# A change to a kernel

A Trainium2 kernel in raw Bass. Each change is traced through the code before it is run; then its result is given, and at the end why.

## The inputs

The reference program's inputs, by name, type and shape:

~~~text
x: float32 [3125, 128]
src: int32 [103125]
dst: int32 [103125]
L0_gnn_Wl1: float32 [128, 128]
L0_gnn_bl1: float32 [128]
L0_gnn_Wr1: float32 [128, 128]
L0_gnn_Wl2: float32 [128, 128]
L0_gnn_bl2: float32 [128]
L0_gnn_Wr2: float32 [128, 128]
L1_gnn_W_self: float32 [128, 128]
L1_gnn_b_self: float32 [128]
L1_gnn_W_neigh: float32 [128, 128]
L1_gnn_b_neigh: float32 [128]
L2_gnn_W_neigh1: float32 [128, 128]
L2_gnn_W_self1: float32 [128, 128]
L2_gnn_b_self1: float32 [128]
L2_gnn_W_neigh2: float32 [128, 128]
L2_gnn_W_self2: float32 [128, 128]
L2_gnn_b_self2: float32 [128]
L2_gnn_W_neigh3: float32 [128, 128]
L2_gnn_W_self3: float32 [128, 128]
L2_gnn_b_self3: float32 [128]
L3_gnn_Wq: float32 [128, 128]
L3_gnn_bq: float32 [128]
L3_gnn_Wk: float32 [128, 128]
L3_gnn_bk: float32 [128]
L3_gnn_Wv: float32 [128, 128]
L3_gnn_bv: float32 [128]
L3_gnn_Wo: float32 [128, 128]
L3_gnn_bo: float32 [128]
L3_gnn_gamma1: float32 [128]
L3_gnn_beta1: float32 [128]
L3_gnn_gamma2: float32 [128]
L3_gnn_beta2: float32 [128]
~~~

## The kernel

This version passes the check below. Parts that the changes do not touch are left out, as marked.

~~~python
from contextlib import ExitStack
import concourse.bass as bass
from concourse import mybir
F32 = mybir.dt.float32
BF16 = mybir.dt.bfloat16
I32 = mybir.dt.int32
ALU = mybir.AluOpType
ACT = mybir.ActivationFunctionType
AX = mybir.AxisListType
ENG = mybir.EngineType
P = 128
N = 3125
E = 103125
D = 128
H = 8
DH = D // H
# ... lines 17 to 25 left out
GC = 4
GS = 6
GE = GC * GS * P
NG = -(-E // GE)
# ... lines 30 to 57 left out
class Num:
    def __init__(self, c, k=None, m=2):
        self.c, self.k, self.m = c, k, m
    def __add__(self, n):
        return Num(self.c + n, self.k, self.m)
    def __sub__(self, n):
        return self + -n
    def value(self, scale=1):
        return self.c * scale if self.k is None else self.k * (self.m * scale) + self.c * scale
    def slot(self, n=2):
        return self.c % n
    def count(self, engine, sem, held=None):
        if self.c > 0:
            engine.wait_ge(sem, self.value())
            if held is not None:
                engine.sem_inc(held, 1)
    def landed(self, engine, sems, held=None):
        if self.c >= 0:
            n = len(sems)
            turn = (self.c // n + 1) * 16
            engine.wait_ge(sems[self.slot(n)], turn if self.k is None else self.k * (self.m // n * 16) + turn)
            if held is not None:
                engine.sem_inc(held, 1)
class Chain:
    def __init__(self, engine, sem):
        self.engine, self.sem, self.steps, self.turned = engine, sem, 0, 0
# ... lines 84 to 87 left out
    def wait(self, number):
        self.engine.wait_ge(self.sem, self.turned + number)
    def settle(self):
        self.engine.wait_ge(self.sem, self.turned + self.steps)
    def step(self, ins):
        self.start(ins)
        self.settle()
    def loop(self, turns, per_turn, body):
        start = self.steps
        with self.engine.Fori(0, turns) as k:
            self.turned = k * per_turn
            body(k)
            assert self.steps - start == per_turn, (self.steps - start, per_turn)
        self.turned = 0
# ... lines 102 to 104 left out
        before = chain.steps
# ... lines 106 to 114 left out
        before = chain.steps
# ... lines 116 to 130 left out
def rows(tensor, dt):
    return tensor[bass.ds(dt.value(P), P), :]
ALL = tuple(range(PASSES))
def program(nc, t):
    with ExitStack() as ctx:
# ... lines 136 to 151 left out
        v.bases = ctx.enter_context(nc.sbuf_tensor("group_bases", [1, LEAD + NG + 4], I32))
        v.iota = ctx.enter_context(nc.sbuf_tensor("iota_f", [P, P], F32))
        v.first_index = ctx.enter_context(nc.sbuf_tensor("first_index", [P, (GS - 1) * GC], I32))
        v.lane = ctx.enter_context(nc.sbuf_tensor("lane_f", [P, 1], F32))
# ... lines 156 to 166 left out
    def __init__(self, whole, start=0):
        self.whole, self.at = whole, start
# ... lines 169 to 179 left out
def phase(nc, stack, tag="", clear=False):
    handles = []
    def sb(name, shape, dt=F32):
        return stack.enter_context(nc.sbuf_tensor(name + tag, shape, dt))
    def ps(name, n):
        return [stack.enter_context(nc.psum_tensor(f"{name}{i}{tag}", [P, 512], F32)) for i in range(n)]
    def sem(name):
        if not clear:
            return stack.enter_context(nc.semaphore(name + tag))
# ... lines 189 to 196 left out
def build_counts(nc, t, v, counts):
# ... lines 198 to 200 left out
    with ExitStack() as ctx:
        sb, ps, sem = phase(nc, ctx, "_build", clear=True)
# ... lines 203 to 216 left out
        one, zero = sb("one", [P, 1]), sb("zero", [P, 1])
# ... lines 218 to 240 left out
        base_row = sb("group_first", [1, LEAD + NG + 4], I32)
        gap = sb("gap", [1, NG])
# ... lines 243 to 247 left out
        consts, start_ready, keys_ready = sem("consts"), sem("start_ready"), sem("keys_ready")
# ... lines 249 to 257 left out
        held = sem("held")
        block = ctx.enter_context(nc.Block())
        @block.sync
        def _(sp):
# ... lines 262 to 279 left out
            sp.dma_start(v.first_index[:, :], t["src_cols"][:, 0:(GS - 1) * GC]).then_inc(first_in, 16)
# ... lines 281 to 283 left out
        def _(pool):
# ... lines 285 to 288 left out
            chain.step(nc.gpsimd.tensor_copy(iota_wide[:, :, :], iota_b[:, :].unsqueeze(2).to_broadcast([P, KW, 4])))
            nc.gpsimd.memset(one[:, :], 1.0).then_inc(consts, 1)
# ... lines 291 to 299 left out
            def make_lanes():
                chain.step(nc.gpsimd.iota(v.iota[:, :].bitcast(I32), [[1, P]], base=0, channel_multiplier=0))
                chain.step(nc.gpsimd.tensor_copy(v.iota[:, :], v.iota[:, :].bitcast(I32)))
                chain.step(nc.gpsimd.iota(v.lane[:, :].bitcast(I32), [[1, 1]], base=0, channel_multiplier=1))
                chain.step(nc.gpsimd.tensor_copy(v.lane[:, :], v.lane[:, :].bitcast(I32)))
# ... lines 305 to 317 left out
            def differences(g):
                g.count(pool, right_ready)
                (g - 1).count(pool, left_ready)
                lows = low_b[:, 0:2 * STREAM].rearrange("p (h m) -> p h m", h=2)[:, :, bass.ds(g.value(GB), BY_POOL)]
                nc.gpsimd.tensor_tensor(square[:, g.slot(), :, :].rearrange("p (h c) n -> p h c n", h=2)[:, :, 0:BY_POOL, :],
                                        place.unsqueeze(1).unsqueeze(1).to_broadcast([P, 2, BY_POOL, P]),
                                        lows.unsqueeze(3).to_broadcast([P, 2, BY_POOL, P]), ALU.subtract).then_inc(diff_ready, 1)
# ... lines 325 to 333 left out
        def _(dve):
# ... lines 335 to 347 left out
            nc.vector.tensor_tensor(row_rel[:, :, :], dst_rows[:, :, :], row_base[:, :].unsqueeze(2).to_broadcast([P, CR, P]),
                                    ALU.subtract).then_inc(rel_ready, 1)
            nc.vector.tensor_tensor(col_rel[:, :], dst_cols[:, :], col_base[:, :], ALU.subtract).then_inc(rel_ready, 1)
            chain.step(nc.vector.tensor_tensor(gap[:, :], v.bases[:, LEAD + 1:LEAD + NG + 1], v.bases[:, LEAD:LEAD + NG], ALU.subtract))
            chain.step(nc.vector.tensor_reduce(gap_flag[:, 0:1], gap[:, :], AX.X, ALU.max))
            chain.step(nc.vector.tensor_scalar(gap_flag[:, 0:1], gap_flag[:, 0:1], float(P), None, ALU.is_gt))
            chain.step(nc.vector.tensor_scalar(gap_flag[:, 1:2], v.bases[:, LEAD + NG - 1:LEAD + NG], float(LASTBASE), None, ALU.is_lt))
# ... lines 355 to 364 left out
            dve.wait_ge(consts, 1)
# ... lines 366 to 369 left out
            chain.step(nc.vector.scalar_tensor_tensor(more, far, float(PAD_DST - 1), here, ALU.min, ALU.is_equal))
# ... lines 371 to 383 left out
            def sides(g):
                keys = key_b[:, 0:2 * STREAM].rearrange("p (h m) -> p h m", h=2)[:, :, bass.ds(g.value(GB), GB)]
                nc.vector.tensor_tensor(right[:, g.slot(), :, :, :], iota_wide[:, :, :].unsqueeze(1).to_broadcast([P, 2, KW, 4]),
                                        keys.unsqueeze(2).to_broadcast([P, 2, KW, 4]), ALU.is_equal).then_inc(right_ready, 1)
# ... lines 388 to 418 left out
        def _(act):
            act.wait_ge(zero_ready, 1)
            nc.scalar.activation(zeros_act, zero[:, :].to_broadcast([P, ends[3] - ends[2]]), ACT.Copy).then_inc(act_zeroed, 1)
            act.wait_ge(consts, 1)
            act.wait_ge(keys_ready, 1)
            def two_squares(g):
                (g - 1).count(act, left_ready)
                both = square[:, g.slot(), :, :].rearrange("p (h c) n -> p h (c n)", h=2)
                for h in range(2):
                    chunk = bass.ds(g.value(GB) + h * STREAM + BY_POOL, 1)
                    nc.scalar.activation(both[:, h, BY_POOL * P:GB * P], place, ACT.Square, bias=low[:, chunk],
                                         scale=-1.0).then_inc(squares_ready, 1)
            def other_squares(g):
                both = square[:, g.slot(), :, :].rearrange("p (h c) n -> p h (c n)", h=2)
                (g + 1).count(act, diff_ready)
                nc.scalar.activation(both[:, :, 0:BY_POOL * P], both[:, :, 0:BY_POOL * P], ACT.Square).then_inc(squares_ready, 1)
            def one_hot(g):
                act.wait_ge(squares_ready, g.value(3) + 3)
                if g.c > 1:
                    act.wait_ge(mm_done, (g - 1).value(GB))
                nc.scalar.activation(left[g.slot()][:, :, :], square[:, g.slot(), :, :], ACT.Relu, bias=one[:, :],
                                     scale=-1.0).then_inc(left_ready, 1)
            def step(g):
                two_squares(g + 1)
                one_hot(g)
                other_squares(g + 1)
# ... lines 445 to 454 left out
        def _(pe):
            def turn(k, flag=False):
                for j in range(UB // GB):
                    g = Num(j, k, UB // GB)
                    pe.wait_ge(right_ready, g.value() + 1)
# ... lines 460 to 476 left out
def dense_layers(nc, t, v, counts, by_edge=False):
    RING = 4
    with ExitStack() as ctx:
        sb, ps, sem = phase(nc, ctx, "_by_edge" if by_edge else "", clear=by_edge)
# ... lines 481 to 488 left out
        bias = [sb("bias_even", [P, 2 * D]), sb("bias_odd", [P, D])]
        inv = sb("inv_count", [P, NT])
        one = sb("one_f", [P, 1])
# ... lines 492 to 511 left out
        consts = sem("pass_consts")
# ... lines 513 to 523 left out
        held = sem("held")
# ... lines 525 to 536 left out
        def sync_passes(sp, passes):
            def load_weights(p):
                for n, name in enumerate(WEIGHTS[p]):
                    sp.dma_start(weights[p % 2][:, n * D:n * D + D], t[name]).then_inc(w_in[p % 2], 16)
                for n, name in enumerate(BIASES[p]):
                    sp.dma_start(bias[p % 2][:, n * D:n * D + D], t[name].partition_broadcast(P)).then_inc(w_in[p % 2], 16)
            def load(p, dt):
                n = nth(ALL, p, dt)
                if p:
                    k = nth(S_IN, p, dt)
                    (k - 1).count(sp, out_ready, held)
                    nth(ALL, p - 1, dt).landed(sp, s_st, held)
                    sp.dma_start(s_in[:, k.slot(), :], rows(v.s[(p - 1) % 2], dt)).then_inc(s_ld[k.slot()], 16)
                if p in X_IN:
                    (n - (RING - 1)).count(sp, h_ready, held)
                    if p:
                        (nth(X_OUT, p, dt) - RING).landed(sp, x_st, held)
                    if p > 2:
                        nth(X_OUT, {3: 2, 6: 3}[p], dt).landed(sp, x_st, held)
# ... lines 556 to 608 left out
                def step(dt):
                    first = dt.k is None and dt.c == 0
                    if not (p == 0 and dt.k is None and dt.c < 2):
                        load_next(p, dt)
                    if p and first:
                        sp.wait_ge(d_done, NT * p)
                        sp.wait_ge(s_ready, NT * p)
                        if p < 6:
                            load_weights(p + 1)
                    stage(lambda d: store_x(p, d), dt, LAG[p][0] + 1)
                    stage(lambda d: store_h(p, d), dt, LAG[p][1] + 1)
                    stage(lambda d: store(p, d), dt, min(LAG[p][3] + 2, PEELED - 1))
                    stage(lambda d: store_queries(p, d), dt, PEELED - 1)
# ... lines 622 to 624 left out
            for sem_, n in ((s_st, nth(ALL, 6, Num(NT - 1))), (x_st, nth(X_OUT, 6, Num(NT - 1))), (h_st, Num(NT - 1)),
                            (q_st, Num(NT - 1))):
                for back in range(len(sem_)):
                    (n - back).landed(sp, sem_, held)
        def pool_passes(pool, passes):
            chain = pool_chain
            if 0 in passes:
                chain.step(nc.gpsimd.memset(y3[0][:, :, YW:YW + 2], 1.0))
                chain.step(nc.gpsimd.memset(one[:, :], 1.0))
                chain.step(nc.gpsimd.memset(root[:, :], 0.5))
                nc.gpsimd.memset(inv_root[:, :], -0.5).then_inc(consts, 1)
                pool.wait_ge(consts, 1)
            if by_edge:
                chain.step(nc.gpsimd.memset(z_in[:, :, :], 0.0))
                nc.gpsimd.memset(one[:, :], 1.0).then_inc(z_zeroed, 1)
# ... lines 640 to 662 left out
            def self_term(p, dt):
# ... lines 664 to 667 left out
                (n - 2).landed(pool, s_st)
                nc.gpsimd.tensor_tensor(s_out[:, n.slot(), 0:D], ys[:, n.slot(), D:2 * D], bias[p % 2][:, 0:D],
                                        ALU.add).then_inc(s_ready, 1)
            for p in passes:
                if p:
                    weights_landed(pool, p)
                if p == 2:
                    nc.gpsimd.tensor_tensor(bias[0][:, 0:D], bias[0][:, 0:D], bias[0][:, D:2 * D], ALU.add).then_inc(bias_summed, 1)
                    pool.wait_ge(bias_summed, 1)
                def step(dt):
                    new_x, norm, _, last = LAG[p]
                    if p < 6:
                        stage(lambda d: self_term(p, d), dt, last + 1)
                    stage(lambda d: h_norm(p, d), dt, norm)
                    stage(lambda d: deviation(p, d), dt, new_x)
                    stage(lambda d: sum_norm(p, d), dt, 0)
                over_tiles(chain, step, LAG[p][3] + 1)
        def tensor_passes(pe, passes):
            chain = pe_chain
            pe.wait_ge(consts, 1)
# ... lines 688 to 710 left out
            def product(p, dt, source):
                width = YW + 1 if p == 1 else YW
                return nc.tensor.matmul(bank(p, dt)[:, 0:width], counts[:, bass.ds(dt.value(P) + source * NA, P)],
                                        y3[(p - 1) % 2][:, source, 0:width], start=source == 0, stop=source == NT - 1)
            def source_for_first_tiles(d):
                (d + 1).count(pe, y_ready)
                for n in range(AHEAD):
                    nc.tensor.matmul(z_bank[n][:, 0:YW + 1], counts[:, bass.ds(d.value(NA) + n * P, P)],
                                     y3[0][:, bass.ds(d.value(), 1), 0:YW + 1].rearrange("p a d -> p (a d)"),
# ... lines 720 to 778 left out
                def step(dt):
                    if p and (dt.k is not None or dt.c < NT):
                        neighbour_sum(p, dt)
                        return
                    filling = dt.k is None and NT <= dt.c and 0 < p < 6 and not by_edge
                    if filling and dt.c == NT:
                        begin(p + 1, FILL[p][0])
                    stage(lambda d: transpose(p, d), dt, TURNED[p])
                    if filling:
                        begin(p + 1, FILL[p][1])
                    stage(lambda d: products(p, d), dt, TURNED[p])
                    if filling:
                        begin(p + 1, FILL[p][2])
                    if p == 0 and not by_edge:
                        stage(source_for_first_tiles, dt, PEELED - 1)
# ... lines 794 to 796 left out
        def scalar_passes(act, passes):
            chain = act_chain
            act.wait_ge(consts, 1)
            if 0 in passes and not by_edge:
                chain.step(nc.scalar.activation(stat[:, 0, LOG1:LOG1 + 1], one[:, :], ACT.Ln))
            def col(n, i):
                return stat[:, n.slot(RING), i:i + 1]
            def turned(p, dt):
# ... lines 805 to 808 left out
            def second(p, dt):
                n = nth(ALL, p, dt)
                if p < 6:
# ... lines 812 to 814 left out
                    nc.scalar.activation(y3[p % 2][:, bass.ds(dt.value(), 1), 0:D].rearrange("p a d -> p (a d)"),
                                         d_bank[n.slot()][:, 0:D], ACT.Copy)
                    nc.scalar.activation(ys[:, n.slot(), :], d_bank[n.slot()][:, 0:2 * D], ACT.Copy).then_inc(ys_ready, 1)
            def query_part(p, dt):
                if p == 6:
# ... lines 820 to 822 left out
                    else:
                        (dt - 2).landed(act, q_st)
                    nc.scalar.activation(q_part[:, dt.slot(), 0:D], qkv[:, dt.slot(), 2 * D:3 * D], ACT.Copy,
                                         scale=float(DH) ** -0.5).then_inc(part_ready, 1)
            def sum_squares(p, dt):
                n = nth(ALL, p, dt)
                if p in NORMED:
                    k = nth(S_IN, p, dt)
                    (k + 1).count(act, out_ready)
                    nc.scalar.activation(junk[:, :], out[:, n.slot(), :], ACT.Square, accum_out=col(n, SS)).then_inc(ss_ready, 1)
# ... lines 833 to 838 left out
            def next_h(p, dt):
                n = nth(ALL, p, dt)
                (n - 1).count(act, t_done)
                if p == 6:
                    (dt - 2).landed(act, h_st)
# ... lines 844 to 846 left out
                if p == 1:
                    (nth(NORMED, p, dt) + 1).count(act, power_ready)
                    nc.scalar.activation(h_out, out[:, n.slot(), :], ACT.Relu, scale=col(n, FAC)).then_inc(h_ready, 1)
                if p in (4, 5):
                    (nth(S_IN, p, dt) + 1).count(act, out_ready)
                    nc.scalar.activation(h_out, out[:, n.slot(), :], ACT.Relu).then_inc(h_ready, 1)
                if p in X_IN:
# ... lines 854 to 856 left out
                    ins = nc.scalar.activation(plain[:, n.slot(), :] if p == 2 else h_out, x_now, ACT.Relu, bias=col(n, NB),
                                               scale=col(n, RSTD))
                    if p != 2:
                        ins.then_inc(h_ready, 1)
                    else:
                        chain.step(ins)
                        nc.scalar.activation(junk[:, :], plain[:, n.slot(), :], ACT.Square, accum_out=col(n, SS2)).then_inc(ss2_ready, 1)
                        (dt + 1).count(act, ss2_ready)
            def logs(p, dt):
                n = nth(ALL, p, dt)
                if p == 2:
                    (nth(SCALED, p, dt) + 1).count(act, clip_ready)
                    chain.step(nc.scalar.activation(col(n, LOG1), col(n, CLIP), ACT.Ln, bias=one[:, :]))
                    nc.scalar.activation(col(n, LOG2), col(n, CLIP), ACT.Ln, bias=one[:, :], scale=-1.0).then_inc(fn_ready, 1)
            def log_map(p, dt):
                n = nth(ALL, p, dt)
                h_out = h[:, n.slot(), :]
                if p == 2:
                    (dt + 1).count(act, fac_ready)
                    nc.scalar.activation(h_out, plain[:, n.slot(), :], ACT.Copy, scale=col(n, FAC)).then_inc(h_ready, 1)
            for p in passes:
                def step(dt):
                    new_x, norm, log, last = LAG[p]
                    if p in (0, 1, 6):
                        stage(lambda d: turned(p, d), dt, TURNED[p])
                    stage(lambda d: log_map(p, d), dt, log)
                    if norm:
                        stage(lambda d: next_h(p, d), dt, norm)
                    stage(lambda d: tanh(p, d), dt, new_x)
                    if p not in (0, 1, 6):
                        stage(lambda d: turned(p, d), dt, TURNED[p])
                    stage(lambda d: second(p, d), dt, last)
                    stage(lambda d: sum_squares(p, d), dt, 0)
                    stage(lambda d: logs(p, d), dt, norm)
                    if p == 6:
                        stage(lambda d: query_part(p, d), dt, last + 2)
                    if not norm:
                        stage(lambda d: next_h(p, d), dt, norm)
                over_tiles(chain, step, LAG[p][3] + 2 * (p == 6))
        def vector_passes(dve, passes):
# ... lines 897 to 899 left out
            def new_out(p, dt):
                n = nth(ALL, p, dt)
                this = out[:, n.slot(), :]
                if p:
# ... lines 904 to 907 left out
                    inv_now = inv[:, bass.ds(dt.value(), 1)]
# ... lines 909 to 914 left out
                    k.landed(dve, s_ld)
# ... lines 916 to 919 left out
            def new_x(p, dt):
# ... lines 921 to 926 left out
                if p:
# ... lines 928 to 937 left out
                    k.landed(dve, x_ld)
# ... lines 939 to 943 left out
                else:
                    k.landed(dve, x_ld)
                chain.step(nc.vector.bn_stats(stat[:, n.slot(RING), BN], x_now))
                dve.sem_inc(held, 1)
# ... lines 948 to 967 left out
            def second(p, dt):
                n = nth(ALL, p, dt)
                nth(ALL, p, dt).count(dve, y_ready)
                if p < 6:
                    part = [y3[p % 2][:, bass.ds(dt.value(), 1), i * D:i * D + D].rearrange("p a d -> p (a d)") for i in range(PARTS)]
# ... lines 973 to 981 left out
            def biased(p, dt):
                n = nth(ALL, p, dt)
                (n + 1).count(dve, d_done)
                (n - 2).landed(dve, s_st)
                if by_edge:
                    (dt - 2).landed(dve, q_st)
                chain.step(nc.vector.tensor_tensor(qkv[:, dt.slot(), 0:2 * D], d_bank[n.slot()][:, 0:2 * D], bias[p % 2][:, :], ALU.add))
                nc.vector.tensor_tensor(qkv[:, dt.slot(), 2 * D:3 * D], d_bank[n.slot()][:, 2 * D:3 * D], bq, ALU.add).then_inc(qkv_ready, 1)
            def input_step(dt):
                last = LAG[0][3] + 1
                if exists(dt, 0):
                    dt.landed(dve, x_ld)
                    seen = chain.start(nc.vector.bn_stats(stat[:, dt.slot(RING), BN], x_in[:, dt.slot(RING), :]))
                if exists(dt, last):
                    split = dt - last
                    parts = [y3[0][:, bass.ds(split.value(), 1), i * D:i * D + D].rearrange("p a d -> p (a d)") for i in range(PARTS)]
# ... lines 998 to 1000 left out
                if exists(dt, 0):
                    chain.wait(seen)
                    dve.sem_inc(held, 1)
# ... lines 1004 to 1015 left out
                def step(dt):
                    if p == 0:
                        input_step(dt)
                        return
                    x, norm, log, last = LAG[p]
                    stage(lambda d: log_factor(p, d), dt, log)
                    if norm > x:
                        stage(lambda d: norm_bias(p, d), dt, norm)
                    if x:
                        stage(lambda d: new_x(p, d), dt, x)
                    stage(lambda d: new_out(p, d), dt, 0)
                    stage(lambda d: log_argument(p, d), dt, norm)
                    if not x:
                        stage(lambda d: new_x(p, d), dt, x)
                    stage(lambda d: second(p, d), dt, last + 1 + 2 * (p == 6))
                    if p == 6:
                        stage(lambda d: biased(p, d), dt, last + 1)
# ... lines 1033 to 1047 left out
def attention(nc, t, v, counts):
    RG = GS
    LEAD_OF_GATHERS = 3
    PAIR = 2 * GS
    WIDE = GC * P
    BN, MV, LOG, RSTD = slice(0, 6), slice(6, 8), 8, 9
    with ExitStack() as ctx:
        room = Room(counts)
        sb, ps, sem = phase(nc, ctx)
        rows_kv = room.take("rows_kv", [P, RG, GC, 2 * D])
        rel_wide = room.take("rel_wide", [P, 2, GE], BF16)
        spread = room.take("spread", [P, 2, GE], BF16)
# ... lines 1060 to 1067 left out
        n2, n2T = room.take("n2", [P, D]), room.take("n2T", [P, D])
        out_sum, res = room.take("out_sum", [P, D]), room.take("res", [P, 2, D])
        src_cols = sb("a_src", [P, NC], I32)
        index = sb("a_index", [P, RG, GC], I32)
        score, clipped = sb("a_score", [P, 2, GC * H]), sb("a_clipped", [P, 2, GC * H])
        first_wide = sb("a_first", [P, LEAD + NG + 4], I32)
# ... lines 1074 to 1079 stand in the diff
        gamma1, beta1 = sb("a_gamma1", [P, D]), sb("a_beta1", [P, D])
        gamma2, beta2 = sb("a_gamma2", [P, 1]), sb("a_beta2", [P, 1])
        bo, ones_row = sb("a_bo", [1, D]), sb("a_ones", [1, P])
        q_bank, acc_bank, p_bank = ps("aq_bank", 2), ps("acc_bank", 2), ps("ap_bank", 2)
        eye = sb("a_eye", [P, P], BF16)
        (t_bank,), (c_bank,) = ps("at_bank", 1), ps("ac_bank", 1)
        src_ld, cols_ld, w_ld = sem("a_src_ld"), sem("a_cols_ld"), sem("a_w_ld")
        wide_ld, q_ld, h_ld, x_ld = ([sem(f"{n}{i}") for i in range(2)] for n in ("a_wide_ld", "a_q_ld", "a_h_ld", "a_x_ld"))
        out_st = sem("a_out_st")
        gathered = [sem(f"a_gathered{i}") for i in range(RG)]
        consts = sem("a_consts")
        index_ready, spread_ready, shift_ready = sem("a_index"), sem("a_spread"), sem("a_shift")
        q_done, prod_done, sum_done, clip_done, exp_done = (sem(f"a_{n}") for n in ("q_done", "prod", "sum", "clip", "exp"))
        pick_done, msg_done, agg_done, acc_done, total_ready = (sem(f"a_{n}") for n in ("pick", "msg", "agg", "acc", "total"))
        turned, eye_ready = sem("a_turned"), sem("a_eye_ready")
# ... lines 1095 to 1097 left out
        held = sem("a_held")
        block = ctx.enter_context(nc.Block())
        def steps_from(i, k=None):
            return Num(i, k, PAIR), Num(i // GS, k, 2), i % GS
        def sub(s):
            return s.k is not None or 0 <= s.c < NS
        def group(g):
            return g.k is not None or 0 <= g.c < NG
        def by_power(g):
            return g.k is None and g.c >= NG - 2
        def over_steps(step, chain=None, per_turn=0):
            for i in range(PAIR):
                step(*steps_from(i))
            def turn(k):
                for i in range(PAIR):
                    step(*steps_from(PAIR + i, k))
            turns = NG // 2 - 2
            if chain is None:
                return turn, turns
            chain.loop(turns, per_turn, turn)
        def tail(step):
            for i in range(PAIR * (NG // 2 - 1), PAIR * (NG // 2) + GS + 3):
                step(*steps_from(i))
        @block.sync
        def _(sp):
# ... lines 1123 to 1130 left out
            def load_wide(g):
                (g - 1).count(sp, spread_ready, held)
                sp.dma_start(rel_wide[:, g.slot(), :], v.rel_rows[bass.ds(g.value(GE), GE)].partition_broadcast(P)).then_inc(
                    wide_ld[g.slot()], 16)
            def load_queries(g, base):
                if g.c >= 2:
                    sp.wait_ge(q_done, (g - 1).value(GS))
                    sp.sem_inc(held, 1)
                sp.dma_start(queries[:, g.slot(), :], v.query_parts[bass.ds(base, P), :]).then_inc(q_ld[g.slot()], 16)
            def load_h(g, base):
                (g - 1).count(sp, h1_ready, held)
                sp.dma_start(h_in[:, g.slot(), :], v.h[bass.ds(base, P), :]).then_inc(h_ld[g.slot()], 16)
            def load_x(g, base):
                (g - 1).count(sp, res_ready, held)
                sp.dma_start(x_in[:, g.slot(), :], v.x[2][bass.ds(base, P), :]).then_inc(x_ld[g.slot()], 16)
            def store(g, base):
                (g + 1).count(sp, res_ready, held)
                if g.c >= 1:
                    sp.wait_ge(out_st, g.value(16))
                    sp.sem_inc(held, 1)
                sp.dma_start(t["out"][bass.ds(base, P), :], res[:, g.slot(), :]).then_inc(out_st, 16)
            def turn(g, regs, i):
                if group(g + 1):
                    load_wide(g + 1)
                    load_queries(g + 1, regs[i + 3])
                if group(g):
                    load_h(g, regs[i + 2])
                if group(g - 2):
                    store(g - 2, regs[i])
                if group(g):
                    load_x(g, regs[i + 2])
            regs = bases(0)
            load_wide(Num(0))
            load_queries(Num(0), regs[2])
            sp.dma_start(wo[:, :], t["L3_gnn_Wo"]).then_inc(w_ld, 16)
            sp.dma_start(bo[:, :], t["L3_gnn_bo"].rearrange("(a n) -> a n", a=1)).then_inc(w_ld, 16)
            sp.dma_start(gamma1[:, :], t["L3_gnn_gamma1"].partition_broadcast(P)).then_inc(w_ld, 16)
            sp.dma_start(beta1[:, :], t["L3_gnn_beta1"].partition_broadcast(P)).then_inc(w_ld, 16)
            sp.dma_start(gamma2[:, :], t["L3_gnn_gamma2"].rearrange("(p a) -> p a", a=1)).then_inc(w_ld, 16)
# ... lines 1170 to 1172 left out
            with sp.Fori(0, NG // 2 - 2) as k:
                regs = bases(1, k)
                for i in range(2):
                    turn(Num(2 + i, k, 2), regs, i)
            for p in range(NG // 2 - 1, NG // 2 + 1):
                regs = bases(p)
                for i in range(2):
                    turn(Num(2 * p + i), regs, i)
            sp.wait_ge(out_st, NG * 16)
        @block.gpsimd
        def _(pool):
# ... lines 1184 to 1189 stand in the diff
                    (s - (RG - 1)).count(pool, msg_done, held)
                    (s - (LEAD_OF_GATHERS - 1)).count(pool, prod_done, held)
                    preloaded = s.k is None and s.c < RG - 1
                    for c in range(GC):
                        column = v.first_index[:, s.c * GC + c:s.c * GC + c + 1] if preloaded else index[:, j, c:c + 1]
                        nc.gpsimd.indirect_dma_start(rows_kv[:, j, c, :], None, v.kv,
                                                     bass.IndirectOffsetOnAxis(column, 0)).then_inc(gathered[j], 16)
            turn, turns = over_steps(step)
# ... lines 1198 to 1202 left out
            for g in range(NG - 2, NG):
# ... lines 1204 to 1206 left out
                    nc.gpsimd.tensor_tensor(stat[:, i, RSTD:RSTD + 1], stat[:, i, LOG:LOG + 1], inv_root[:, :],
                                            ALU.pow).then_inc(ready, 1)
        @block.scalar
        def _(act):
            chain = Chain(act, act_steps)
# ... lines 1212 to 1218 stand in the diff
                chain.step(nc.scalar.activation(stat[:, i, LOG:LOG + 1], stat[:, i, MV.start + 1:MV.stop], ACT.Ln, bias=eps[:, :]))
                nc.scalar.activation(stat[:, i, RSTD:RSTD + 1], stat[:, i, LOG:LOG + 1], ACT.Exp, scale=-0.5).then_inc(ready, 1)
            def step(s, g, j):
                if sub(s):
                    (s + 1).count(act, clip_done)
                    (s - 2).count(act, agg_done)
                    nc.scalar.activation(msg[:, s.slot(3), :, D:TW], clipped[:, s.slot(), :].rearrange("p (c h) -> p c h", c=GC),
                                         ACT.Exp).then_inc(exp_done, 1)
                if sub(s):
                    (s + 1).count(act, turned)
                    nc.scalar.activation(pick[:, s.slot(3), :, :], p_bank[s.slot()][:, :].rearrange("p (c n) -> p c n", c=GC),
# ... lines 1230 to 1235 stand in the diff
                    (g1 + 1).count(act, acc_done)
                    (g1 - 1).count(act, h1_ready)
                    nc.scalar.activation(total[:, g1.slot(), :], acc_bank[g1.slot()][:, 0:TW], ACT.Copy).then_inc(total_ready, 1)
                if j == 0 and group(g2):
                    (g2 + 1).count(act, t_done)
                    g2.count(act, c_done)
                    nc.scalar.activation(n2T[:, :], t_bank[:, 0:P], ACT.Identity, bias=beta2[:, :], scale=gamma2[:, :]).then_inc(n2T_ready, 1)
                if j == 3 and group(g1) and not by_power(g1):
# ... lines 1244 to 1250 stand in the diff
            pe.wait_ge(consts, 3)
            pe.wait_ge(eye_ready, 1)
            pe.wait_ge(w_ld, 96)
            def step(s, g, j):
                if sub(s):
                    if j == 0:
                        (g + 1).count(pe, spread_ready)
                        g.landed(pe, q_ld)
                    (s - 1).count(pe, prod_done)
                    for c in range(GC):
                        for i in range(PARTS):
                            ins = nc.tensor.matmul(q_bank[s.slot()][:, c * P:c * P + P],
                                                   spread[:, g.slot(), (j * GC + c) * P:(j * GC + c) * P + P],
                                                   queries[:, g.slot(), i * D:i * D + D], start=i == 0, stop=i == PARTS - 1)
                    ins.then_inc(q_done, 1)
                    (s - 1).count(pe, pick_done)
                    for c in range(GC):
                        ins = nc.tensor.matmul(p_bank[s.slot()][:, c * P:c * P + P],
                                               spread[:, g.slot(), (j * GC + c) * P:(j * GC + c) * P + P], eye[:, :],
                                               start=True, stop=True)
                    ins.then_inc(turned, 1)
                s2 = s - 2
                if sub(s2):
                    ga = g if j >= 2 else g - 1
                    if j == 2:
                        (ga - 1).count(pe, total_ready)
                    (s2 + 1).count(pe, msg_done)
                    (s2 + 1).count(pe, pick_done)
                    (s2 + 1).count(pe, exp_done)
                    for c in range(GC):
                        ins = nc.tensor.matmul(acc_bank[ga.slot()][:, 0:TW], pick[:, s2.slot(3), c, :], msg[:, s2.slot(3), c, :],
                                               start=j == 2 and c == 0, stop=False)
                    ins.then_inc(agg_done, 1)
                g1, g2 = g - 1, g - 2
                ending = g.k is None and g.c == NG
                if j == (0 if ending else 1) and group(g1):
                    (g1 + 1).count(pe, shift_ready)
                    g1.count(pe, total_ready)
                    nc.tensor.matmul(acc_bank[g1.slot()][:, 0:TW], shift[:, g1.slot(), :], total[:, (g1 - 1).slot(), :],
                                     start=False, stop=True).then_inc(acc_done, 1)
                if j == 0 and group(g2):
                    (g2 + 1).count(pe, n2_ready)
                    g2.count(pe, n2T_ready)
                    nc.tensor.transpose(t_bank[:, 0:P], n2[:, :], v.ident[:, :]).then_inc(t_done, 1)
                if j == 1 and group(g2):
                    (g2 + 1).count(pe, n2T_ready)
                    g2.count(pe, res_ready)
                    nc.tensor.matmul(c_bank[:, 0:D], n2T[:, :], wo[:, :], start=True, stop=False)
                    nc.tensor.matmul(c_bank[:, 0:D], ones_row[:, :], bo[:, :], start=False, stop=True).then_inc(c_done, 1)
            turn, turns = over_steps(step)
            with pe.Fori(0, turns) as k:
                turn(k)
            tail(step)
        @block.vector
        def _(dve):
            chain = Chain(dve, dve_steps)
            dve.wait_ge(cols_ld, 16)
            nc.vector.tensor_copy(eye[:, :], v.ident[:, :]).then_inc(eye_ready, 1)
# ... lines 1309 to 1320 stand in the diff
                                        shift_col[:, bass.ds(g.value(), 1)].to_broadcast([P, P]), ALU.is_equal).then_inc(shift_ready, 1)
            def attended(g):
                tot = total[:, g.slot(), :]
                (g + 1).count(dve, total_ready)
                chain.step(nc.vector.tensor_scalar(den[:, 0, :], tot[:, D:TW], 0.001, None, ALU.add))
                chain.step(nc.vector.reciprocal(den[:, 1, :], den[:, 0, :]))
                chain.step(nc.vector.tensor_tensor(h1[:, :].rearrange("p (h d) -> p h d", h=H), tot[:, 0:D].rearrange("p (h d) -> p h d", h=H),
                                                   den[:, 1, :].unsqueeze(2).to_broadcast([P, H, DH]), ALU.mult))
                g.landed(dve, h_ld)
# ... lines 1330 to 1332 left out
                dve.sem_inc(held, 1)
                nc.vector.bn_aggr(stat[:, 0, MV], stat[:, 0, BN]).then_inc(var1, 1)
            def normed(y, x, i):
                return nc.vector.scalar_tensor_tensor(y, x, stat[:, i, MV.start:MV.start + 1],
                                                      stat[:, i, RSTD:RSTD + 1].to_broadcast([P, D]), ALU.subtract, ALU.mult)
# ... lines 1338 to 1343 left out
            def first_norm(g):
# ... lines 1345 to 1352 left out
                dve.sem_inc(held, 1)
                nc.vector.bn_aggr(stat[:, 1, MV], stat[:, 1, BN]).then_inc(var2, 1)
            def second_norm(g):
                (g + 1).count(dve, rstd2)
                if not by_power(g):
                    refine(1)
                g.count(dve, t_done)
                normed(n2[:, :], h2[:, g.slot(), :], 1).then_inc(n2_ready, 1)
            def result(g):
                (g + 1).count(dve, c_done)
                chain.step(nc.vector.scalar_tensor_tensor(out_sum[:, :], c_bank[:, 0:D], 0.0, h2[:, g.slot(), :], ALU.max, ALU.add))
                g.landed(dve, x_ld)
# ... lines 1365 to 1371 stand in the diff
                if sub(s):
                    turn = (s.c // RG + 1) * 16 * GC
                    dve.wait_ge(gathered[j], turn if s.k is None else s.k * (PAIR // RG * 16 * GC) + turn)
                    (s + 1).count(dve, q_done)
                    nc.vector.tensor_tensor(prod[:, :].rearrange("p (c d) -> p c d", c=GC), q_bank[s.slot()][:, :].rearrange("p (c d) -> p c d", c=GC),
                                            rows_kv[:, j, :, 0:D], ALU.mult).then_inc(prod_done, 1)
                    (s + 1).count(dve, prod_done)
                    nc.vector.tensor_reduce(score[:, s.slot(), :], prod[:, :].rearrange("p (n d) -> p n d", d=DH), AX.X,
                                            ALU.add).then_inc(sum_done, 1)
                if sub(s1):
                    (s1 + 1).count(dve, exp_done)
                    wide = msg[:, s1.slot(3), :, :]
                    nc.vector.tensor_tensor(wide[:, :, 0:D].rearrange("p c (h d) -> p c h d", h=H),
                                            rows_kv[:, (j - 1) % RG, :, D:2 * D].rearrange("p c (h d) -> p c h d", h=H),
                                            wide[:, :, D:TW].unsqueeze(3).to_broadcast([P, GC, H, DH]), ALU.mult).then_inc(msg_done, 1)
                if sub(s):
# ... lines 1388 to 1395 stand in the diff
                if j == (0 if ending else 3) and group(g1):
                    attended(g1)
                if j == (1 if ending else 2) and group(g2):
                    result(g2)
                if j == (2 if ending else 4) and group(g1):
                    first_norm(g1)
                if j == (3 if ending else 5) and group(g1):
                    second_norm(g1)
            over_steps(step, chain, 2 * 15)
            tail(step)
def add_by_edge(nc, t, v, sb, stack, tag, bank, table=None):
# ... lines 1407 to 1419 left out
    same, before = sb("same", [P, P], dt), sb("before", [P, P])
# ... lines 1421 to 1425 left out
    cols_in, consts, low_ready, zeroed, tables_ready, landed, row_in, staged = (sem(n) for n in ("cols_in", "consts", "low_ready", "zeroed", "tables_ready", "landed", "row_in", "staged"))
    got, clip_ready, exp_ready, msg_ready = (sem(n) for n in ("got", "clip", "exp", "msg"))
    summed, new_ready, dve_steps, pool_steps, held = (sem(n) for n in ("summed", "new", "dve", "pool", "held"))
# ... lines 1429 to 1433 left out
    def chunk_before(engine, k):
        if not isinstance(k, int):
            engine.wait_ge(landed, k * 16)
    with nc.Block() as block:
        @block.sync
        def _(sp):
            sp.dma_start(src_cols[:, :], t["src_cols"]).then_inc(cols_in, 16)
            sp.dma_start(dst_cols[:, :], t["dst_cols"]).then_inc(cols_in, 16)
            sp.wait_ge(consts, 1)
# ... lines 1443 to 1446 left out
            sp.sem_inc(tables_ready, 1)
            def chunk(k):
                chunk_before(sp, k)
                sp.sem_inc(held, 1)
                sp.dma_start(dst_row[:, :], t["dst_flat"][bass.ds(k * P, P)].partition_broadcast(P)).then_inc(row_in, 16)
            over_chunks(sp, chunk)
            sp.wait_ge(landed, NCE * 16)
        @block.gpsimd
        def _(pool):
# ... lines 1456 to 1459 left out
            nc.gpsimd.affine_select(out=lower[:, :], in_=ones[:, :], compare_op=ALU.is_gt, fill=0.0, base=0,
                                    pattern=[[-1, P]], channel_multiplier=1).then_inc(consts, 1)
            pool.wait_ge(tables_ready, 1)
            def chunk(k):
                pool.wait_ge(staged, k + 1)
                pool.sem_inc(held, 1)
# ... lines 1466 to 1472 left out
                pool.sem_inc(held, 1)
                nc.gpsimd.indirect_dma_start(v.totals, bass.IndirectOffsetOnAxis(target[:, :], 0), new[:, :], None,
                                             bounds_check=NP - 1, oob_is_err=False).then_inc(landed, 16)
# ... lines 1476 to 1499 left out
        def _(dve):
# ... lines 1501 to 1505 left out
            dve.wait_ge(consts, 1)
            def chunk(k):
# ... lines 1508 to 1510 left out
                chain.step(nc.vector.tensor_scalar(same[:, :], dst_row[:, :], dst_f[:, at], None, ALU.is_equal))
# ... lines 1512 to 1514 left out
                if attend:
# ... lines 1516 to 1521 left out
                    nc.vector.tensor_tensor(msg[:, 0:D].rearrange("p (h d) -> p h d", h=H),
                                            rows_in[:, D:2 * D].rearrange("p (h d) -> p h d", h=H),
                                            msg[:, D:TW].unsqueeze(2).to_broadcast([P, H, DH]), ALU.mult).then_inc(msg_ready, 1)
# ... lines 1525 to 1540 left out
def attention_by_edge(nc, t, v, work):
    with ExitStack() as ctx:
# ... lines 1543 to 1547 left out
        with ExitStack() as edge:
# ... lines 1549 to 1552 left out
            with nc.Block() as block:
                @block.sync
                def _(sp):
                    sp.dma_start(rows_[:, :], v.totals[0:P, :]).then_inc(ld, 16)
                    with sp.Fori(1, NT) as k:
                        sp.wait_ge(copied, k)
                        sp.sem_inc(held, 1)
                        sp.dma_start(rows_[:, :], v.totals[bass.ds(k * P, P), :]).then_inc(ld, 16)
                @block.vector
                def _(dve):
                    with dve.Fori(0, NT) as k:
                        dve.wait_ge(ld, k * 16 + 16)
                        nc.vector.tensor_copy(wide[:, :].rearrange("p (h d) -> p h d", h=H),
                                              rows_[:, D:TW].unsqueeze(2).to_broadcast([P, H, DH])).then_inc(widened, 1)
# ... lines 1567 to 1579 left out
def finish(nc, t, v, sums, tag=""):
    with ExitStack() as ctx:
        sb, ps, sem = phase(nc, ctx, tag)
# ... lines 1583 to 1600 left out
        BN, MV, VE, RSTD = slice(0, 6), slice(6, 8), 8, 9
        a_bank, b_bank, c_bank = ps("fa_bank", 2), ps("fb_bank", 2), ps("fc_bank", 2)
        w_in, consts = sem("f_w_in"), sem("f_consts")
# ... lines 1604 to 1609 left out
        held = sem("f_held")
        block = ctx.enter_context(nc.Block())
        @block.sync
        def _(sp):
# ... lines 1614 to 1622 left out
            def store(dt, n=P):
                (dt + 1).count(sp, res_ready, held)
                sp.dma_start(t["out"][bass.ds(dt.value(P), n), :], res[0:n, dt.slot(RING), :]).then_inc(st[dt.slot(RING)], 16)
            def step(dt):
                stage(load_h, dt, 0)
                stage(load_x, dt, 1)
                stage(store, dt, LAST)
            over_tiles(Chain(sp, sp_steps), step, LAST - 1)
            store(Num(NT - 1), N - (NT - 1) * P)
            for back in range(RING):
                Num(NT - 1 - back).landed(sp, st, held)
        @block.gpsimd
        def _(pool):
            chain = Chain(pool, pool_steps)
            chain.step(nc.gpsimd.memset(ones_row[:, :], 1.0))
            nc.gpsimd.memset(inv_root[:, :], -0.5).then_inc(consts, 1)
            pool.wait_ge(consts, 1)
            pool.wait_ge(w_in, 16 * 6)
            def deviation(i):
                def one(dt):
# ... lines 1643 to 1646 left out
                return one
            def scale(dt):
# ... lines 1649 to 1652 left out
            def result(dt):
                (dt + 1).count(pool, total_ready)
                dt.landed(pool, x_ld)
                (dt - RING).landed(pool, st)
                nc.gpsimd.tensor_tensor(res[:, dt.slot(RING), :], total[:, dt.slot(), :], x_in[:, dt.slot(RING), :],
                                        ALU.add).then_inc(res_ready, 1)
            def step(dt):
                stage(deviation(0), dt, FIRST)
                stage(scale, dt, SECOND + 1)
                stage(result, dt, LAST)
                stage(deviation(1), dt, SECOND)
            over_tiles(chain, step, LAST)
        @block.tensor
        def _(pe):
            pe.wait_ge(w_in, 16 * 6)
            pe.wait_ge(consts, 1)
# ... lines 1669 to 1682 left out
            def step(dt):
                stage(transpose_values, dt, 0)
                stage(transpose_normed, dt, SECOND + 1)
                stage(product, dt, SECOND + 1)
            over_tiles(Chain(pe, sp_steps), step, LAST)
        @block.scalar
        def _(act):
# ... lines 1690 to 1693 left out
            def relu(dt):
                (dt + 1).count(act, c_done)
                (dt - 1).count(act, total_ready)
                nc.scalar.activation(prod[:, dt.slot(), :], c_bank[dt.slot()][:, 0:D], ACT.Relu).then_inc(prod_ready, 1)
            def step(dt):
                stage(relu, dt, LAST)
                stage(copy, dt, SECOND + 1)
            over_tiles(Chain(act, act_steps), step, LAST)
        @block.vector
        def _(dve):
            chain = Chain(dve, dve_steps)
            dve.wait_ge(w_in, 16 * 6)
            def step(dt):
# ... lines 1707 to 1716 left out
                if on[1]:
                    (first + 1).count(dve, a_done)
                    first.landed(dve, h_ld)
                    nc.vector.tensor_tensor(h1_now, a_bank[first.slot()][:, 0:P], h_in[:, first.slot(RING), :],
                                            ALU.add).then_inc(a_read, 1)
                if on[0]:
                    at = bass.ds(values.value(P), P)
# ... lines 1724 to 1741 left out
                if on[1]:
                    chain.wait(bn0_step)
                    dve.sem_inc(held, 1)
# ... lines 1745 to 1756 left out
                if on[2]:
                    chain.wait(bn1_step)
                    dve.sem_inc(held, 1)
# ... lines 1760 to 1763 left out
def kernel(**inputs):
# ... lines 1765 to 1768 left out
    for name, a in inputs.items():
# ... lines 1770 to 1775 left out
        elif name == "dst":
            arrays["dst_flat"] = np.pad(a, (0, NC * P + 2 * P - E), constant_values=PAD_DST)
            a = arrays["dst_flat"][0:NC * P]
            edge_first = a[GE:NG * GE:GE]
            arrays["group_first"] = np.pad(edge_first, (LEAD + 1, 4), constant_values=((0, N),))
            arrays["chunk_first"] = np.pad(np.repeat(np.pad(edge_first, (1, 0)), GC * GS), (0, NC - NG * GC * GS))
# ... lines 1782 to 1793 left out
~~~

## The check

Each version is built for the chip and then run in the instruction-level simulator with its race detector on. The run must end, and the outputs must be finite and agree with the reference within bounds. A version can fail by a data race, a semaphore race, a deadlock, NaN or inf, wrong values, a read of memory that it has not written, or a refusal by the build. The simulator fills memory that was never written with NaN and refuses most reads of bytes that still belong to an earlier tile.

## Change 1, to the kernel above

~~~diff
--- before.py
+++ after.py
@@ -1074,6 +1074,7 @@
         based = sb("a_based", [P, LEAD + NG + 4])
         shift_col = sb("a_shift_col", [P, NG])
         den = sb("a_den", [P, 2, H])
+        apart, one = sb("a_apart", [P, GE], BF16), sb("a_one", [P, 1])
         stat = sb("a_stat", [P, 2, 12])
         eps, inv_root = sb("a_eps", [P, 1]), sb("a_inv_root", [P, 1])
         wo = sb("a_wo", [P, D])
@@ -1184,6 +1185,7 @@
             nc.gpsimd.memset(total[:, 1, :], 0.0).then_inc(consts, 1)
             nc.gpsimd.memset(ones_row[:, :], 1.0).then_inc(consts, 1)
             nc.gpsimd.memset(eps[:, :], EPS_LN).then_inc(consts, 1)
+            nc.gpsimd.memset(one[:, :], 1.0).then_inc(consts, 1)
             def step(s, g, j):
                 if sub(s):
                     (s - (RG - 2)).count(pool, index_ready, held)
@@ -1212,7 +1214,14 @@
             act.wait_ge(src_ld, 16)
             def stage_index(s, j):
                 nc.scalar.activation(index[:, j, :], src_cols[:, bass.ds(s.value(GC), GC)], ACT.Copy).then_inc(index_ready, 1)
-            act.wait_ge(consts, 3)
+            act.wait_ge(consts, 4)
+            def spread_queries(g):
+                g.landed(act, wide_ld)
+                chain.step(nc.scalar.activation(apart[:, :], rel_wide[:, g.slot(), :], ACT.Square, bias=v.lane[:, :], scale=-1.0))
+                if g.c >= 2:
+                    act.wait_ge(turned, (g - 1).value(GS))
+                nc.scalar.activation(spread[:, g.slot(), :], apart[:, :], ACT.Relu, bias=one[:, :], scale=-1.0).then_inc(spread_ready, 1)
+            spread_queries(Num(0))
             act.wait_ge(w_ld, 96)
             def rstd(g, i, var, ready):
                 (g + 1).count(act, var)
@@ -1230,6 +1239,8 @@
                                          ACT.Copy).then_inc(pick_done, 1)
                 if sub(s + (RG - 1)):
                     stage_index(s + (RG - 1), (j - 1) % RG)
+                if j == 1 and group(g + 1):
+                    spread_queries(g + 1)
                 g1, g2 = g - 1, g - 2
                 ending = g.k is None and g.c == NG
                 if j == (0 if ending else 2) and group(g1):
@@ -1244,7 +1255,7 @@
                     rstd(g1, 0, var1, rstd1)
                 if j == 4 and group(g1) and not by_power(g1):
                     rstd(g1, 1, var2, rstd2)
-            over_steps(step, chain, 4)
+            over_steps(step, chain, 6)
             tail(step)
         @block.tensor
         def _(pe):
@@ -1309,12 +1320,6 @@
             chain.step(nc.vector.tensor_scalar(based[:, :], first_wide[:, :], float(LASTBASE), None, ALU.min))
             chain.step(nc.vector.tensor_tensor(shift_col[:, :], based[:, LEAD - 1:LEAD - 1 + NG], based[:, LEAD:LEAD + NG], ALU.subtract))
             chain.step(nc.vector.tensor_scalar(shift_col[:, :], shift_col[:, :], v.lane[:, :], None, ALU.add))
-            def spread_queries(g):
-                g.landed(dve, wide_ld)
-                if g.c >= 2:
-                    dve.wait_ge(turned, (g - 1).value(GS))
-                nc.vector.tensor_tensor(spread[:, g.slot(), :], rel_wide[:, g.slot(), :], v.lane[:, 0:1].to_broadcast([P, GE]),
-                                        ALU.is_equal).then_inc(spread_ready, 1)
             def shift_nodes(g):
                 (g - 1).count(dve, acc_done)
                 nc.vector.tensor_tensor(shift[:, g.slot(), :], v.iota[:, :],
@@ -1365,7 +1370,6 @@
                 if g.c >= 2:
                     dve.wait_ge(out_st, (g - 1).value(16))
                 nc.vector.tensor_tensor(res[:, g.slot(), :], out_sum[:, :], x_in[:, g.slot(), :], ALU.add).then_inc(res_ready, 1)
-            spread_queries(Num(0))
             dve.wait_ge(w_ld, 96)
             def step(s, g, j):
                 s1 = s - 1
@@ -1388,8 +1392,6 @@
                     (s + 1).count(dve, sum_done)
                     nc.vector.tensor_scalar(clipped[:, s.slot(), :], score[:, s.slot(), :], -5.0, 5.0, ALU.max, ALU.min).then_inc(clip_done, 1)
                 g1, g2 = g - 1, g - 2
-                if j == 1 and group(g + 1):
-                    spread_queries(g + 1)
                 if j == 0 and group(g):
                     shift_nodes(g)
                 ending = g.k is None and g.c == NG
~~~

### Trace

1. The hunks, in order.
- New SBUF `apart` [P, 3072] BF16 (6144 B per partition) and `one` [P, 1] F32.
- Pool gains a memset of `one` that increments `consts`.
- ACT waits for `consts` 4 instead of 3, defines `spread_queries` (Square into `apart`, Relu into `spread`, increment of `spread_ready`) and calls it for group 0.
- ACT's `step` calls it for g + 1 at j == 1.
- ACT's loop constant goes from 4 to 6.
- DVE loses the definition, the group 0 call and the j == 1 call, together with its waits on `wide_ld` and `turned`.

2. Space and names. Growth is 6148 B per partition. The total cannot be formed, because lines 1060 to 1067 and the shared tensors are left out. The large tiles come through `room.take` out of `counts`, and the visible `sb` tensors are small. The names `a_apart` and `a_one` collide with no printed name.

3. Is `one` written before ACT reads it? Pool's first printed instructions increment `consts` in order: `total`, `ones_row`, `eps`, `one`. ACT's `act.wait_ge(consts, 4)` precedes `spread_queries(Num(0))`, and four increments need all four memsets. PE still waits for 3, which covers `ones_row` and `total`. Closed for ACT and PE.

4. Can another user of `consts` be shifted by the added increment? `inv_root` is allocated here and used in Pool's final `ALU.pow`. Its memset is not among the printed lines, and lines 1198 to 1202 are left out. If that memset used `consts` with an absolute wait, the count would be off by one. The printed lines do not show it, so this stays as uncertainty.

5. Chain count. In a turn of 12 steps, g takes two values. Each gives one chained Ln in `rstd(g1, 0, ...)` and one in `rstd(g1, 1, ...)`, four in all. Each j == 1 adds one chained Square, two in all. 4 + 2 = 6 matches `over_steps(step, chain, 6)`. Before the loop the chain has the Square of group 0, Squares of groups 1 and 2, and two Ln: 5 steps. In trip k the first settle waits for 6k + 6, which is the sixth step at k = 0. At k = 14 it waits for 90, after 5 + 84 = 89 earlier steps. The DVE constant 2 * 15 is untouched, since the removed body held no `chain.step`.

6. Which groups are spread? NG = 34 and turns = 15. The prologue covers groups 1 and 2. The loop has g = 2 + 2k and 3 + 2k, so it spreads 3 to 32. The tail at g = 32 spreads 33, and g = 33 fails `group(g + 1)`. With the initial call, all 34 are made once, in order.

7. Load wait. For group 3 (c = 3, k = 0), `landed` waits for (3 // 2 + 1) * 16 = 32 on `wide_ld[1]`: groups 1 and 3. At k = 14, group 31 waits for 14 * 16 + 32 = 256, and sixteen odd groups 1 to 31 give 256. The next load on a slot waits for `spread_ready` of the group there, which ACT raises after this wait. No other load can fill the count.

8. Does SP overwrite `rel_wide` while Square reads it? `load_wide(g)` waits for `spread_ready` >= g - 1, raised by the Relu of group g - 2. That Relu is issued after `chain.step` has settled the Square. The last read is complete.

9. Square to Relu through `apart`: same-engine read after write. `chain.step` waits for the Square's increment before the Relu issues, so the data is there.

10. Does Square of g + 1 overwrite `apart` while Relu of g reads it? No direct wait names `spread_ready` on ACT. At step (g, 0), PE waits for `spread_ready` >= g + 1, then issues matmuls ending in `turned`. ACT waits for `turned` >= 6g + 1 in that step before reaching (g, 1). For groups 0 and 1, PE waits for 1 and ACT waits for `turned` 1. The earlier Relu is ordered before the Square.

11. `spread` slot reuse. Group 2 waits for `turned` >= 6, all six subs of group 0. In the loop, g = 3 at k = 0 waits for 12, and g = 3 + 28 = 31 waits for 14 * 12 + 12 = 180. The q matmuls also read `spread`, but each precedes the matmul with the `turned` increment. The tensor engine page of the Trainium skill states that MATMULs start and complete in program order, so `turned` covers both readers.

12. Deadlock? ACT at (g, 1) waits for `turned` 6g, but its pick needed 6g + 2 already. It also waits for the load of g + 1 from SP turn g. That SP turn needs turn g - 1 finished: `q_done` 6(g - 1), `h1_ready` g - 2 and `res_ready` g - 2. The result is that of group g - 3, made by DVE at (g - 1, 2). Its needs from ACT lie at (g - 1, 0) or before. At the start SP issues `load_wide(Num(0))` before the weights, and ACT spreads group 0 before its `w_ld` wait. No cycle appears.

13. Values. Square gives (lane - rel)². A match gives 0, and integer mismatches give at least 1, which BF16 rounding does not take below 1. Relu(1 - x) gives exactly 1 or 0. Large pads stay finite in BF16. The ScalarE page of the Trainium skill states func(scale * in + bias) with [P, 1] pointers, so the `v.lane` and `one` operands are legal, all in SBUF.

14. What goes with the removed DVE block? Its `turned` and `wide_ld` waits guarded only its own `spread` write and `rel_wide` read. DVE's remaining reads of `q_bank`, `rows_kv`, `msg` and `total` have their own waits. `v.lane` is still read by `shift_col`, and on ACT it comes from the earlier build phase.

15. Weighing. The riskiest new access is the rewrite of `apart`, closed by PE's `spread_ready` wait and ACT's `(s + 1).count(act, turned)`. Counts, slots and values agree. What stays open is an unprinted use of `consts` around `inv_root`, which would show as a race. The forecast is a pass.

Verdict before the run: it passes the check (chance of passing: 70 in 100).

### Result

The version failed with a data race.

~~~text
RaceCondition: Single-core race (core 0)
WRITE(out) without proper synchronization with prior op WRITE(out) that updates a_out_st to 32, but this WRITE only waited on a_out_st >= 16. Both are SDMA packets (numbered per (queue, engine) ring, over the whole run, in the order their producers registered them): prior is packets on HWDGE queue of SP (qSPDynamicHW) engines 0,1,2,3,4,5,6,7,8,9,10,11,12,13,14,15 (#617 on engine 0); current is packets on HWDGE queue of SP (qSPDynamicHW) engines 0,1,2,3,4,5,6,7,8,9,10,11,12,13,14,15 (#622 on engine 0): the two DMAs spray these bytes over their engines differently (or the simulator does not know [cut]
Prior Instruction I-13293 :  SP DMACopy out=[dt.float32@out_set:R[SP_tmp_13291][[128, 128], [1, 128]], R64[SP_bcreg1_lo:SP_bcreg1_hi]] in=[dt.float32@counts_set+18288:[[39264, 128], [1, 128]], R64[SP_bcreg1_lo:SP_bcreg1_hi]] queue=qSPDynamicHW mode=Copy oob_is_err=True cce_op=AluOpType.bypass single_packet=False ant_dge_precooked=True  update:S[a_out_st]+=16
Current Instruction I-13252 :  SP DMACopy out=[dt.float32@out_set:R[SP_tmp_13250][[128, 128], [1, 128]], R64[SP_bcreg1_lo:SP_bcreg1_hi]] in=[dt.float32@counts_set+18160:[[39264, 128], [1, 128]], R64[SP_bcreg1_lo:SP_bcreg1_hi]] queue=qSPDynamicHW mode=Copy oob_is_err=True cce_op=AluOpType.bypass single_packet=False ant_dge_precooked=True  update:S[a_out_st]+=16
~~~

## Trying a fix

Both writes are SP stores to `out` (message cut after the spray remark). The prior, raising `a_out_st` to 32, is group 1's; the current reads `res` slot 0: group 2 at k = 1. In the loop that store is `Num(0, k, 2)`, so `if g.c >= 1` drops its wait; 16 comes from group 1's store. Before, DVE waited for `wide_ld` of group 5, issued after group 1's store, at (4, 1), before `result(2)` at (4, 2) raised `res_ready`. A DMA increment lands after its engine's earlier writes, so that covered it. Removing DVE's `spread_queries(g + 1)` cut this; ACT's wait follows everything `result(2)` needs. The store must itself count its predecessors. `load_queries` and `spread_queries` have c >= 3 in loops; `result` reuses `res` behind `x_ld`.

~~~diff
--- before.py
+++ after.py
@@ -1147,5 +1147,5 @@
             def store(g, base):
                 (g + 1).count(sp, res_ready, held)
-                if g.c >= 1:
+                if g.k is not None or g.c >= 1:
                     sp.wait_ge(out_st, g.value(16))
                     sp.sem_inc(held, 1)
~~~

Each loop store of group 2k now waits for 32k, exactly the increments of groups 0 to 2k - 1, all issued earlier on SP, so no deadlock arises. At k = 0 the wait is for 0 and holds at once. Space and chain counts stay. `res` reuse rests on `load_x(g)` being issued after `store(g - 2)`, and `result(2)` already ran without complaint. A later hidden dependence on DVE's old `wide_ld` wait is the main risk. Chance of passing: 85 in 100.

The patched version passed the check.

The run confirms that counting `out_st` before each even loop store closes the race; the patched version was not run on a chip. The patch cures the fault and keeps the spread on ACT. An even group's store in the loop no longer overlaps the store before it, which is the order that their overlapping rows need. In `result`, `if g.c >= 2` is still false on every loop turn, so reuse of `res` there rests on `x_ld`. An explicit wait at that place would be sturdier.

## Why change 1 failed

The deciding rule is on the DMA engines page of the Trainium skill: a shared queue does not order the writes of two DMAs, and the order to rely on is a wait for the earlier one's full completion count. An increment does land after its engine's earlier writes, so DVE's old full-count wait on a later load likely stood in for the missing wait. A chip is exposed too, as the stores write overlapping bytes; damage there was not run.

The trace in hindsight. Step 14 is the false step: "Its `turned` and `wide_ld` waits guarded only its own `spread` write and `rel_wide` read." It checked the other operands of DVE but not what the removed wait ordered for later instructions. Step 12 used the `res_ready` wait of SP's `store`, but no step evaluated the `out_st` guard there or the one in `result`.

The printed code shows where to look. Asking what puts store 1 before store 2 leads through `res_ready` to DVE's waits on loads. Before `result(2)` raises `res_ready`, the latest of these in the changed version are the `x_ld` and the `h_ld` of group 2. Both belong to loads issued before store 1, so neither can stand in for the missing wait.

`res` slot 0 is a different case. `result` of group 2 waits for the `x_ld` of group 2, which SP issues after store 0. Within one ring a later packet's write comes after an earlier packet's read, so store 0 has likely read the slot by then. The patched version leaves that order implicit, and its run passed.

Step 12 is also loose: DVE reaches (g - 1, 2) only after `exp_done` of (g - 1, 1), so its needs from ACT do not end at (g - 1, 0). That Exp is issued before the `spread_queries` of its step, so the absence of a cycle stands. Step 15 ranked `apart` as riskiest, though its ordering holds.

To carry over. When a semaphore wait moves to another engine, list what later instructions on the old engine, and engines they signal, drew from it. Evaluate guards such as `g.c >= 1` with the loop's own constant, since they can be false on every trip.
